# A change to a kernel

A Trainium2 kernel in Tile for eight cores. Each change is traced through the code before it is run; then its result is given, and at the end why.

## The reference

~~~python
import numpy as np
import jax
import jax.numpy as jnp
def _softmax(x, axis=-1):
    return jax.nn.softmax(x, axis=axis)
def _gelu(x):
    return jax.nn.gelu(x, approximate=True)
def _silu(x):
    return jax.nn.silu(x)
def _sigmoid(x):
    return jax.nn.sigmoid(x)
def _layernorm(x, axis=-1, eps=1e-05):
    m = jnp.mean(x, axis=axis, keepdims=True)
    v = jnp.var(x, axis=axis, keepdims=True)
    return (x - m) / jnp.sqrt(v + eps)
def _scatter_add(tgt, idx, src, axis=0):
    return tgt.at[idx].add(src)
def _segment_sum(src, seg, n):
    return jax.ops.segment_sum(src, seg, n)
kernel_name = 'mk_adj_resnorm_d4_adj_r2_f84c0d'
def setup_float32(seed: int=0):
    np.random.seed(seed)
    _w = jnp.asarray
    def _rec_inputs():
        import jax
        import jax.numpy as jnp
        _gk = jax.random.key(0)
        x = -0.0005207 + 1.001 * jax.random.normal(jax.random.fold_in(_gk, 1), (4096, 128), jnp.float32)
        _a = jax.random.bernoulli(jax.random.fold_in(_gk, 2), 0.00390625, (4096, 4096))
        _a = jnp.logical_or(_a, jnp.eye(4096, dtype=bool))
        _af = _a.astype(jnp.float32)
        _af = _af * jax.random.uniform(jax.random.fold_in(_gk, 3), (4096, 4096), jnp.float32, 0.05, 0.00012207)
        adj = _af
        return (x, adj)
    x, adj = _rec_inputs()
    def _L0_gnn_setup():
        import jax, jax.numpy as jnp
        import numpy as np
        N_NODES = 4096
        D_FEAT = 128
        key = jax.random.key(0)
        k1, k2, k3, k4, k5 = jax.random.split(key, 5)
        X = jax.random.normal(k1, (N_NODES, D_FEAT), dtype=jnp.float32)
        A_hat = jax.random.uniform(k2, (N_NODES, N_NODES), dtype=jnp.float32) / N_NODES
        w_global = jax.random.uniform(k3, (1,), dtype=jnp.float32)
        w_local = jax.random.uniform(k4, (N_NODES,), dtype=jnp.float32)
        W_agg = jax.random.normal(k5, (D_FEAT, D_FEAT), dtype=jnp.float32) / np.sqrt(D_FEAT)
        return {'X': X, 'A_hat': A_hat, 'w_global': w_global, 'w_local': w_local, 'W_agg': W_agg}
    _L0_gnn_all = _L0_gnn_setup()
    _L0_gnn_in = {k: v for k, v in _L0_gnn_all.items() if k in ('w_global', 'w_local', 'W_agg')}
    del _L0_gnn_all
    def _L1_gnn_setup():
        import jax, jax.numpy as jnp
        import numpy as np
        N = 4096
        D = 128
        DENSITY = 0.02
        key = jax.random.key(0)
        k1, k2, k3, k4 = jax.random.split(key, 4)
        inputs = jax.random.normal(k1, (N, D), dtype=jnp.float32)
        vals = jax.random.uniform(k2, (N, N), dtype=jnp.float32, minval=0.1, maxval=1.0)
        mask = jax.random.uniform(k3, (N, N), dtype=jnp.float32) < DENSITY
        adj = jnp.where(mask, vals, 0.0)
        H_v = 0.1 * jax.random.normal(k4, (D, 1), dtype=jnp.float32)
        return {'inputs': inputs, 'adj': adj, 'H_v': H_v}
    _L1_gnn_all = _L1_gnn_setup()
    _L1_gnn_in = {k: v for k, v in _L1_gnn_all.items() if k in ('H_v',)}
    del _L1_gnn_all
    def _L2_gnn_setup():
        import jax, jax.numpy as jnp
        import numpy as np
        N = 10000
        D = 128
        F = 128
        K = F // 8
        key = jax.random.key(0)
        k1, k2, k3, k4, k5 = jax.random.split(key, 5)
        h = jax.random.normal(k1, (N, D), dtype=jnp.float32)
        adj = jax.random.uniform(k2, (N, N), dtype=jnp.float32)
        W1 = jax.random.normal(k3, (D, K), dtype=jnp.float32) * 0.05
        W2 = jax.random.normal(k4, (K, D, F), dtype=jnp.float32) * 0.05
        b = jax.random.normal(k5, (K, F), dtype=jnp.float32) * 0.05
        return {'h': h, 'adj': adj, 'W1': W1, 'W2': W2, 'b': b}
    _L2_gnn_all = _L2_gnn_setup()
    _L2_gnn_in = {k: v for k, v in _L2_gnn_all.items() if k in ('W1', 'W2', 'b')}
    del _L2_gnn_all
    def _L3_gnn_setup():
        import jax, jax.numpy as jnp
        import numpy as np
        N_NODES = 8192
        D_FEAT = 128
        key = jax.random.key(0)
        k1, k2, k3 = jax.random.split(key, 3)
        x = jax.random.normal(k1, (N_NODES, D_FEAT), dtype=jnp.float32)
        adj_matrix = jax.random.uniform(k2, (N_NODES, N_NODES), dtype=jnp.float32) / N_NODES
        W = jax.random.normal(k3, (D_FEAT, D_FEAT), dtype=jnp.float32) / np.sqrt(D_FEAT)
        b = jnp.zeros((D_FEAT,), dtype=jnp.float32)
        return {'x': x, 'adj_matrix': adj_matrix, 'W': W, 'b': b}
    _L3_gnn_all = _L3_gnn_setup()
    _L3_gnn_in = {k: v for k, v in _L3_gnn_all.items() if k in ('W', 'b')}
    del _L3_gnn_all
    return {'x': x, 'adj': adj, 'L0_gnn_w_global': _L0_gnn_in['w_global'], 'L0_gnn_w_local': _L0_gnn_in['w_local'], 'L0_gnn_W_agg': _L0_gnn_in['W_agg'], 'L1_gnn_H_v': _L1_gnn_in['H_v'], 'L2_gnn_W1': _L2_gnn_in['W1'], 'L2_gnn_W2': _L2_gnn_in['W2'], 'L2_gnn_b': _L2_gnn_in['b'], 'L3_gnn_W': _L3_gnn_in['W'], 'L3_gnn_b': _L3_gnn_in['b']}
def reference_float32(x, adj, L0_gnn_w_global, L0_gnn_w_local, L0_gnn_W_agg, L1_gnn_H_v, L2_gnn_W1, L2_gnn_W2, L2_gnn_b, L3_gnn_W, L3_gnn_b):
    import jax
    import jax.numpy as jnp
    def _L0_gnn_ref(X, A_hat, w_global, w_local, W_agg):
        import jax, jax.numpy as jnp
        import numpy as np
        N_NODES = 4096
        D_FEAT = 128
        agg = jax.nn.relu(A_hat @ X @ W_agg)
        s = (jax.nn.sigmoid(w_global) * jax.nn.sigmoid(w_local))[:, None]
        return s * agg + X - s * X
    def _L1_gnn_ref(inputs, adj, H_v):
        import jax, jax.numpy as jnp
        import numpy as np
        N = 4096
        D = 128
        DENSITY = 0.02
        scores = jnp.squeeze(inputs @ H_v, -1)
        mask = adj != 0.0
        logits = adj * scores[None, :]
        neg = jnp.asarray(jnp.finfo(logits.dtype).min, logits.dtype)
        logits = jnp.where(mask, logits, neg)
        m = jnp.max(logits, axis=1, keepdims=True)
        e = jnp.where(mask, jnp.exp(logits - m), 0.0)
        s = jnp.sum(e, axis=1, keepdims=True)
        weights = e / jnp.where(s > 0, s, 1.0)
        return weights @ inputs
    def _L2_gnn_ref(h, adj, W1, W2, b):
        import jax, jax.numpy as jnp
        import numpy as np
        N = 10000
        D = 128
        F = 128
        K = F // 8
        node = h @ W1
        hw = jnp.einsum('nc,kcf->nkf', h, W2)
        x = jnp.einsum('nk,nkf->nf', node, hw)
        x = adj @ x
        x = x + node @ b
        return jax.nn.relu(x)
    def _L3_gnn_ref(x, adj_matrix, W, b):
        import jax, jax.numpy as jnp
        import numpy as np
        N_NODES = 8192
        D_FEAT = 128
        h = jnp.einsum('nd,ed->ne', x, W) + b
        return jnp.matmul(adj_matrix, h)
    x = _layernorm(x + _L0_gnn_ref(x, adj, L0_gnn_w_global, L0_gnn_w_local, L0_gnn_W_agg), axis=-1)
    x = _layernorm(x + _L1_gnn_ref(x, adj, L1_gnn_H_v), axis=-1)
    x = _layernorm(x + _L2_gnn_ref(x, adj, L2_gnn_W1, L2_gnn_W2, L2_gnn_b), axis=-1)
    x = _layernorm(x + _L3_gnn_ref(x, adj, L3_gnn_W, L3_gnn_b), axis=-1)
    return x
_drawn_inputs = setup_float32
def setup_float32(seed=0):
    import zlib
    import numpy as np
    out = dict(_drawn_inputs(seed))
    spreads = {'L3_gnn_b': (0.0, 0.1)}
    factors = {'L0_gnn_w_local': 8.0, 'L1_gnn_H_v': 4.178}
    for name, (base, spread) in spreads.items():
        noise = np.random.default_rng([zlib.crc32(name.encode()), seed]).standard_normal(out[name].shape)
        drawn = base * np.exp(spread * noise) if base else spread * noise
        out[name] = jnp.asarray(drawn.astype(out[name].dtype))
    for name, factor in factors.items():
        out[name] = (out[name] * factor).astype(out[name].dtype)
    return out
def setup_inputs():
    return {k: jnp.asarray(v).astype(jnp.bfloat16) for k, v in setup_float32(0).items()}
def reference(**inputs):
    out = reference_float32(**{k: v.astype(jnp.float32) for k, v in inputs.items()})
    return jax.tree.map(lambda v: v.astype(jnp.bfloat16), out)
~~~

## The kernel

This version passes the check below. Lines that stand in the diff are not repeated here, as marked.

~~~python
import concourse.bass as bass
from concourse import mybir
from concourse.masks import make_identity
AF = mybir.ActivationFunctionType
OP = mybir.AluOpType
AX = mybir.AxisListType
ET = mybir.EngineType
BF = mybir.dt.bfloat16
F32 = mybir.dt.float32
U16 = mybir.dt.uint16
# ... lines 11 to 19 stand in the diff
def kernel(tc, ins, outs):
    nc = tc.nc
    pid = nc.sync.partition_id()
    with tc.sbuf_pool(name="const", bufs=1) as cp, tc.sbuf_pool(name="work", bufs=1) as wk, \
            tc.psum_pool(name="psum", bufs=1) as pp:
        with tc.manual_schedule():
            body(tc, nc, pid, ins, outs, cp, wk, pp)
def body(tc, nc, pid, ins, outs, cp, wk, pp):
    x, adj, out = ins["x"], ins["adj"], outs[0]
    act, dve, pool, pe, sp = nc.scalar, nc.vector, nc.gpsimd, nc.tensor, nc.sync
    A = cp.tile([128, 8, 4, 512], BF, name="A")
    AT = cp.tile([128, 32, 512], BF, name="AT")
    MK = cp.tile([128, 2, 32, 256], BF, name="MK")
    ZE = cp.tile([128, 2, 32, 256], BF, name="ZE")
    xs = cp.tile([128, 16, 2, 128], BF, name="xs")
    xo = cp.tile([128, 4, 128], BF, name="xo")
    sc_all = cp.tile([128, 8, 4], F32, name="sc_all")
    x1_all = cp.tile([128, 2, 8, 2, 129], BF, name="x1_all")
    z_all = cp.tile([128, 2, 8, 2, 129], BF, name="z_all")
    def as_rows(t):
        return t[:].rearrange("p h r q f -> p (h r q f)")[:, 0:4096].rearrange(
            "p (h r q f) -> p h r q f", h=2, r=8, q=2)
    x3_all, o_all = as_rows(x1_all), as_rows(z_all)
# ... lines 43 to 51 stand in the diff
    b2 = cp.tile([16, 128], BF, name="b2")
    w3 = cp.tile([128, 128], BF, name="w3")
    hb = cp.tile([128, 128], BF, name="hb")
# ... lines 55 to 75 stand in the diff
    load_x(8, 12)
    load_a(4)
    load_x(12, 16)
    sp.dma_start(out=xo[:].rearrange("p (h q) f -> p h q f", h=2),
                 in_=x[bass.ds(pid * 512, 512), :].rearrange("(h p q) f -> p h q f", h=2, q=2))
    load_a(5)
    sp.dma_start(out=wagg[:], in_=ins["L0_gnn_W_agg"][:, :])
    sp.dma_start(out=hb[:], in_=ins["L1_gnn_H_v"][:, :].rearrange("f o -> (o f)").partition_broadcast(128))
    load_a(6)
    load_a(7)
    sp.dma_start(out=w3[:], in_=ins["L3_gnn_W"][:, :])
    sp.dma_start(out=w1[:], in_=ins["L2_gnn_W1"][:, :])
    sp.dma_start(out=b2[:], in_=ins["L2_gnn_b"][:, :])
    sp.dma_start(out=b3[:], in_=ins["L3_gnn_b"][:].partition_broadcast(128))
    sp.dma_start(out=w2[:], in_=ins["L2_gnn_W2"].rearrange("k c f -> c k f"))
    idb = cp.tile([128, 128], BF, name="idb")
# ... lines 92 to 110 stand in the diff
        sems = iter(cc.sems)
        def send(dst, src, pat=GATHER):
            sem = next(sems)
            inc = cc.remote_dma_broadcast_einops(dst, src, remote_sem=sem, repeat=pat)
            return lambda: cc.wait_inc(sem, inc, acquire=[dst])
        sg = wk.tile([128, 5], F32, name="sg")
        s = wk.tile([128, 4], F32, name="s")
        s2 = wk.tile([128, 4], F32, name="s2")
        hc = wk.tile([128, 128], F32, name="hc")
        hm = wk.tile([128, 1], F32, name="hm")
# ... lines 121 to 129 stand in the diff
            for q in range(2):
                for b in range(4):
                    pe.transpose(p[:, q, b, :], A[:, u // 2, b, 256 * (u % 2) + q:256 * (u % 2) + 256:2], idb[:])
            dst = AT[:, 2 * u:2 * u + 2, :].rearrange("p k (b i) -> p k b i", b=4)
            if u < 15:
                act.copy(dst, p[:])
            else:
                act.copy(dst[:, 0], p[:, 0])
                dve.tensor_copy(dst[:, 1], p[:, 1])
        def layer0(u):
            for q in range(2):
# ... lines 141 to 166 stand in the diff
            if u >= 2:
# ... lines 168 to 182 stand in the diff
                dve.tensor_scalar(hc[:], hb[:], hm[:, 0:1], None, OP.subtract)
                for b in range(4):
                    pool.tensor_scalar(base[:, b], xo[:, b], s2[:, b:b + 1], 0.0, OP.mult, OP.add)
        layer0(14)
        layer0(15)
        pa = [bank(1 + h, [128, 2, 128], F32, f"pa{h}") for h in range(2)]
        for h in range(2):
            cols = slice(256 * h, 256 * h + 256)
            dve.tensor_tensor(gb[:, cols], g[:, cols], sB[:, cols], OP.mult)
            for q in range(2):
                b = 2 * h + q
                pe.matmul(pa[h][:, q], lhsT=gb[:, b * 128:(b + 1) * 128], rhs=wagg[:],
                          start=(q == 0), stop=True, skip_group_check=True)
        for h in range(2):
            dve.scalar_tensor_tensor(y[:, 2 * h:2 * h + 2], pa[h][:], 0.0, base[:, 2 * h:2 * h + 2], OP.max, OP.add)
        def ln_stats(y, bs, name):
            n = len(bs)
            st = wk.tile([128, n, 6], F32, name=name + "st")
            mv = wk.tile([128, n, 2], F32, name=name + "mv")
            rs = wk.tile([128, n], F32, name=name + "rs")
            nm = wk.tile([128, n], F32, name=name + "nm")
            for i, b in enumerate(bs):
                dve.bn_stats(st[:, i], y[:, b])
            for i in range(n):
                dve.bn_aggr(mv[:, i], st[:, i])
            return mv, rs, nm
        def ln_rstd(mv, rs):
            act.activation(rs[:], mv[:, :, 1], AF.Ln, bias=epst[:, 0:1])
            act.activation(rs[:], rs[:], AF.Exp, scale=-0.5)
        def ln_shift(mv, rs, nm):
            dve.scalar_tensor_tensor(nm[:], mv[:, :, 0], -1.0, rs[:], OP.mult, OP.mult)
        def ln_apply(dst, y, bs, rs, nm, engines):
            for i, b in enumerate(bs):
                e = engines[i]
                if e == "a":
                    act.activation(dst(b), y[:, b], AF.Identity, scale=rs[:, i:i + 1], bias=nm[:, i:i + 1])
                else:
                    eng = dve if e == "v" else pool
# ... lines 221 to 248 stand in the diff
        x3f = x1f
        ob = wk.tile([128, 4, 128], BF, name="ob")
        y2 = wk.tile([128, 4, 128], F32, name="y2")
        y3 = y4 = y2
        rec = wk.tile([128, 4], F32, name="rec")
        nT = wk.tile([16, 512], BF, name="nT")
        x2T = wk.tile([128, 512], BF, name="x2T")
# ... lines 256 to 318 stand in the diff
                mrow = fb.tile([128, 4], F32, name="mrow")
                dgt = fb.tile([128, 128], F32, name="dgt")
                rm = fb.tile([128, 4], F32, name="rm")
                ef = fb.tile([128, 4, 128], BF, name="ef")
                eT = fb.tile([128, 4, 128], BF, name="eT")
                xs32 = xs[:].rearrange("p u q f -> p (u q f)").bitcast(F32)
                acc = xs32[:, 0:516].rearrange("p (b f) -> p b f", b=4)
                zf = xs32[:, 516:1028].rearrange("p (b f) -> p b f", b=4)
                pen = xs32[:, 1028:1540].rearrange("p (b f) -> p b f", b=4)
                sP = bank(4, [128, 128], F32, "sP")
                tP = bank(5, [128, 4, 128], BF, "tP")
                oP = [bank(6 + h, [128, 2, 256], F32, f"oP{h}") for h in range(2)]
                A6 = A[:].rearrange("p r b (h c q) -> p r b h c q", h=2, q=2)
                def true_logits(r, b):
                    dve.tensor_scalar(dgt[:], idf[:], sc_all[:, bass.ds(r, 1), b], None, OP.mult)
                    pe.matmul(sP[:], lhsT=ones[:], rhs=dgt[:], start=True, stop=True)
                    a = A6[:, bass.ds(r, 1), :, b // 2, :, b % 2].rearrange("p r b c -> p (r b) c")
                    dve.tensor_scalar(pen, a, 0.0, -3e38, OP.is_equal, OP.mult)
                    for i in range(4):
                        dve.tensor_tensor(zf[:, i], a[:, i], sP[:], OP.mult)
                    dve.tensor_tensor(zf, zf, pen, OP.add)
                dve.memset(mrow[:], -1e38)
                dve.memset(acc, 0.0)
                with tc.For_i(0, 8, 1) as r:
                    for b in range(4):
                        true_logits(r, b)
                        dve.tensor_reduce(rm[:], zf, AX.X, OP.max)
                        dve.tensor_tensor(mrow[:], mrow[:], rm[:], OP.max)
                dve.tensor_scalar(mrow[:], mrow[:], -1.0, None, OP.mult)
                with tc.For_i(0, 8, 1) as r:
                    for b in range(4):
                        true_logits(r, b)
                        for i in range(4):
                            act.activation(ef[:, i], zf[:, i], AF.Exp, bias=mrow[:, i:i + 1])
                            pe.transpose(tP[:, i], ef[:, i], idb[:])
                        dve.tensor_copy(eT[:], tP[:])
                        xv = x1_all[:, b // 2, bass.ds(r, 1), b % 2, :].rearrange("p r f -> p (r f)")
                        for i in range(4):
                            pe.matmul(oP[i // 2][:, i % 2, 0:129], lhsT=eT[:, i], rhs=xv,
                                      start=(i % 2 == 0), stop=True, skip_group_check=True)
                        for h in range(2):
                            dve.tensor_tensor(acc[:, 2 * h:2 * h + 2], acc[:, 2 * h:2 * h + 2], oP[h][:, :, 0:129], OP.add)
# ... lines 361 to 496 stand in the diff
        w_x3 = []
        for h in range(2):
            bs = (2 * h, 2 * h + 1)
            dve.scalar_tensor_tensor(y3[:, 2 * h:2 * h + 2], acc2[h][:, :, 0:128], 0.0,
                                     x2f[:, 2 * h:2 * h + 2], OP.max, OP.add)
            mv, rs, nm = ln_stats(y3, bs, f"l2{h}")
            ln_rstd(mv, rs)
            ln_shift(mv, rs, nm)
            ln_apply(lambda b: x3b[:, b], y3, bs, rs, nm, "va")
            w_x3.append(send(x3_all[:, h], x3b[:, 2 * h:2 * h + 2]))
            dve.tensor_copy(rsum[:, 2 * h:2 * h + 2], acc2[h][:, :, 128])
            ln_apply(lambda b: x3f[:, b], y3, bs, rs, nm, "pp")
        for w in w_x3:
            w()
        for b in ball:
            dve.scalar_tensor_tensor(base3[:, b], b3[:], rsum[:, b:b + 1], x3f[:, b], OP.mult, OP.add)
        g3 = [bank(4 + h, [128, 256], F32, f"g3{h}") for h in range(2)]
        def spmm3(jh, ih):
            for r in range(8):
                for qj in range(2):
                    t = 4 * r + 2 * jh + qj
                    pe.matmul(g3[ih][:], lhsT=x3_all[:, jh, r, qj, :], rhs=AT[:, t, 256 * ih:256 * ih + 256],
                              start=(jh == 0 and r == 0 and qj == 0), stop=(jh == 1 and r == 7 and qj == 1))
        spmm3(0, 0)
        spmm3(0, 1)
        spmm3(1, 0)
        outr = out.rearrange("(r h p q) f -> h p r q f", r=8, h=2, q=2)
        w_o = []
        for h in range(2):
            bs = (2 * h, 2 * h + 1)
            cols = slice(256 * h, 256 * h + 256)
            dve.tensor_copy(yb[:, cols], g3[h][:])
            if h == 0:
                spmm3(1, 1)
            p4 = bank(6 + h, [128, 2, 128], F32, f"p4{h}")
            for q in range(2):
                b = 2 * h + q
                pe.matmul(p4[:, q], lhsT=yb[:, b * 128:(b + 1) * 128], rhs=w3T[:],
                          start=(q == 0), stop=True, skip_group_check=True)
            dve.tensor_tensor(y4[:, 2 * h:2 * h + 2], p4[:], base3[:, 2 * h:2 * h + 2], OP.add)
            mv, rs, nm = ln_stats(y4, bs, f"l3{h}")
            ln_rstd(mv, rs)
            ln_shift(mv, rs, nm)
            ln_apply(lambda b: ob[:, b], y4, bs, rs, nm, "va")
            w_o.append(send(o_all[:, h], ob[:, 2 * h:2 * h + 2]))
        for h in range(2):
            w_o[h]()
            sp.dma_start(out=outr[h], in_=o_all[:, h])
~~~

## The check

Each version is built for the chip and then run in the instruction-level simulator with its race detector on. The run must end, and the outputs must be finite and agree with the reference within bounds. A version can fail by a data race, a semaphore race, a deadlock, NaN or inf, wrong values, a read of memory that it has not written, or a refusal by the build. The simulator fills memory that was never written with NaN and refuses most reads of bytes that still belong to an earlier tile. Tile gives a tile its slot at its first write; tiles of one tag take their slots in the order in which the code first writes them, while other ready work may be reordered; a deadlock over slots is found when the kernel is built.

## Change 1, to the kernel above

~~~diff
--- before.py
+++ after.py
@@ -11,9 +11,10 @@
 I32 = mybir.dt.int32
 EPS = 1e-5
 RING = ("core_a", "core_b", "hbm")
-SAFE_LOGIT = 6.0
-MUL, SUB = (3, 4, 5), (0, 1, 2, 6, 7)
-POOL_SLOTS = (7, 10, 11, 15, 18, 19, 22, 23, 26, 27, 30, 31)
+SUM_LO, SUM_HI = 0.007, 8000.0
+POOL_MUL = ((0, 1, 2), (0, 1, 2))
+DVE_MUL = ((), (3, 4))
+SPLIT_Z = (6, 7)
 GATHER = "R p q f -> S p R q f"
 def input_shard_spec():
     return {"adj": (RING, None), "L0_gnn_w_local": (RING,)}
@@ -43,9 +44,7 @@
     scr = ZE[:, 1].rearrange("p t i -> p (t i)")
     scf32 = scr.bitcast(F32)
     base = scf32[:, 0:512].rearrange("p (b f) -> p b f", b=4)
-    dg = scf32[:, 512:1024].rearrange("p (b f) -> p b f", b=4)
-    sB = scf32[:, 1024:1536]
-    mx = scr[:, 4096:6144].bitcast(U16)
+    sB = scf32[:, 512:1024]
     wagg = cp.tile([128, 128], BF, name="wagg")
     w1 = cp.tile([128, 16], BF, name="w1")
     w2 = cp.tile([128, 16, 128], BF, name="w2")
@@ -55,21 +54,27 @@
     b3 = cp.tile([128, 128], BF, name="b3")
     wl = cp.tile([128, 4], BF, name="wl")
     wg = cp.tile([128, 1], BF, name="wg")
+    wlB = cp.tile([128, 512], BF, name="wlB")
     def bank(i, shape, dt, name):
         return pp.tile(shape, dt, name=name, tag=f"b{i}")
+    act.preload_act_table_set("natural_log_exp_and_others")
     xr = x.rearrange("(u p q) f -> p u q f", u=16, q=2)
     ar = adj.rearrange("(h p q) j -> p h q j", h=2, q=2)
-    def load_a(r):
+    def load_a(r, c0=0, c1=512):
         for h in range(2):
-            sp.dma_start(out=A[:, r, 2 * h:2 * h + 2], in_=ar[:, h, :, 512 * r:512 * r + 512])
+            eng = act if h and r == 0 else sp
+            eng.dma_start(out=A[:, r, 2 * h:2 * h + 2, c0:c1], in_=ar[:, h, :, 512 * r + c0:512 * r + c1])
     def load_x(u0, u1):
         sp.dma_start(out=xs[:, u0:u1], in_=xr[:, u0:u1])
-    load_a(0)
+    load_a(0, 0, 256)
+    load_a(0, 256, 512)
+    load_x(0, 2)
     load_a(1)
-    load_x(0, 4)
+    load_x(2, 4)
     sp.dma_start(out=wl[:].rearrange("p (h q) -> p h q", h=2),
                  in_=ins["L0_gnn_w_local"].rearrange("(h p q) -> p h q", h=2, q=2))
     sp.dma_start(out=wg[:], in_=ins["L0_gnn_w_global"][:].partition_broadcast(128))
+    sp.dma_start(out=wlB[:], in_=ins["L0_gnn_w_local"][:].partition_broadcast(128))
     load_a(2)
     load_x(4, 8)
     load_a(3)
@@ -92,19 +97,17 @@
     idf = cp.tile([128, 128], F32, name="idf")
     ones = cp.tile([128, 128], F32, name="ones")
     epst = cp.tile([128, 1], F32, name="epst")
-    okv = cp.tile([128, 1], F32, name="okv")
     x1b = wk.tile([128, 4, 129], BF, name="x1b")
     zb = wk.tile([128, 4, 129], BF, name="zb")
     dve.memset(ZE[:, 0, 0:2], 0.0)
     dve.memset(ones[:], 1.0)
     dve.memset(epst[:], EPS)
-    dve.memset(okv[:], 1.0)
     make_identity(nc, idb[:])
     make_identity(nc, idf[:])
     pool.memset(x1b[:, :, 128:129], 1.0)
     pool.memset(zb[:, :, 128:129], 1.0)
     warm = bank(1, [128, 512], F32, "warm")
-    for i in range(6):
+    for i in range(5):
         pe.matmul(warm[:], lhsT=ZE[:, 0, 0, 0:128], rhs=ZE[:, 0, 0:2, :].rearrange("p t i -> p (t i)"), start=True, stop=True)
     with tc.collective(replica_groups=[list(range(8))], sems=9,
                        shared_outs=[sc_all[:], x1_all[:], z_all[:]]) as cc:
@@ -121,9 +124,6 @@
         gb = wk.tile([128, 512], BF, name="gb")
         w3T = wk.tile([128, 128], BF, name="w3T")
         y = wk.tile([128, 4, 128], F32, name="y")
-        amf = wk.tile([128, 1], F32, name="amf")
-        mx1 = wk.tile([128, 1], U16, name="mx1")
-        AU = A[:].bitcast(U16)
         g = bank(0, [128, 512], F32, "g")
         def transposes(u):
             p = bank(4 + u % 4, [128, 2, 4, 128], BF, "tp")
@@ -141,26 +141,29 @@
                 pe.matmul(g[:], lhsT=xs[:, u, q, :], rhs=AT[:, 2 * u + q, :],
                           start=(u == 0 and q == 0), stop=(u == 15 and q == 1))
         def mask(r):
-            mk = MK[:, :, 4 * r:4 * r + 4].rearrange("p h t i -> p t h i")
-            at = AT[:, 4 * r:4 * r + 4].rearrange("p t (h i) -> p t h i", h=2)
-            if r in MUL:
-                dve.tensor_scalar(mk, at, 0.0, None, OP.not_equal)
+            for h in range(2):
+                mk, at = MK[:, h, 4 * r:4 * r + 4], AT[:, 4 * r:4 * r + 4, 256 * h:256 * h + 256]
+                if r in POOL_MUL[h] + DVE_MUL[h]:
+                    dve.tensor_scalar(mk, at, 0.0, None, OP.not_equal)
+                else:
+                    dve.tensor_scalar(mk, at, 0.0, -1.0, OP.is_equal, OP.mult)
+        def sigmoids(step):
+            if step == 0:
+                dve.tensor_scalar(sg[:, 0:4], wl[:], -1.0, 87.0, OP.mult, OP.min)
+                dve.tensor_scalar(sg[:, 4:5], wg[:], -1.0, 87.0, OP.mult, OP.min)
+                dve.tensor_scalar(sB.rearrange("p (h q i) -> p h q i", h=2, q=2),
+                                  wlB[:].rearrange("p (h i q) -> p h q i", h=2, q=2), -1.0, 87.0, OP.mult, OP.min)
+            elif step == 1:
+                act.activation(sg[:], sg[:], AF.Exp)
+                act.activation(sB, sB, AF.Exp)
             else:
-                dve.tensor_scalar(mk, at, 0.0, -1.0, OP.is_equal, OP.mult)
-        def fold(r):
-            rows = lambda r: AU[:, r].rearrange("p b j -> p (b j)")
-            dve.tensor_tensor(mx, rows(0) if r == 1 else mx, rows(r), OP.max)
-        def sigmoids():
-            dve.tensor_scalar(sg[:, 0:4], wl[:], -1.0, 87.0, OP.mult, OP.min)
-            dve.tensor_scalar(sg[:, 4:5], wg[:], -1.0, 87.0, OP.mult, OP.min)
-            act.activation(sg[:], sg[:], AF.Exp)
-            dve.tensor_scalar(sg[:], sg[:], 1.0, None, OP.add)
-            dve.reciprocal(sg[:], sg[:])
-            dve.tensor_scalar(s[:], sg[:, 0:4], sg[:, 4:5], None, OP.mult)
-            dve.tensor_scalar(s2[:], s[:], -1.0, 2.0, OP.mult, OP.add)
-            for b in range(4):
-                pool.tensor_scalar(dg[:, b], idf[:], s[:, b:b + 1], 0.0, OP.mult, OP.add)
-        ps = None
+                dve.tensor_scalar(sg[:], sg[:], 1.0, None, OP.add)
+                dve.reciprocal(sg[:], sg[:])
+                dve.tensor_scalar(s[:], sg[:, 0:4], sg[:, 4:5], None, OP.mult)
+                dve.tensor_scalar(s2[:], s[:], -1.0, 2.0, OP.mult, OP.add)
+                dve.tensor_scalar(sB, sB, 1.0, None, OP.add)
+                dve.reciprocal(sB, sB)
+                dve.tensor_scalar(sB, sB, sg[:, 4:5], None, OP.mult)
         for u in range(16):
             r = u // 2
             transposes(u)
@@ -168,15 +171,8 @@
                 layer0(u - 2)
             if u % 2 == 0 and r >= 1:
                 mask(r - 1)
-            if u % 2:
-                if r >= 1:
-                    fold(r)
-            if u == 5:
-                sigmoids()
-            if u == 9:
-                ps = bank(1, [128, 512], F32, "ps")
-                pe.matmul(ps[:], lhsT=ones[:], rhs=dg.rearrange("p b i -> p (b i)"), start=True, stop=True)
-                act.copy(sB, ps[:])
+            if u in (5, 7, 9):
+                sigmoids((u - 5) // 2)
             if u == 13:
                 dve.tensor_reduce(hm[:], hb[:], AX.X, OP.add)
                 dve.tensor_scalar(hm[:], hm[:], 1.0 / 128, None, OP.mult)
@@ -221,28 +217,27 @@
                     eng.tensor_scalar(dst(b), y[:, b], rs[:, i:i + 1], nm[:, i:i + 1], OP.mult, OP.add)
         x1f = wk.tile([128, 4, 128], F32, name="x1f")
         sco = wk.tile([128, 4], F32, name="sco")
-        junk = wk.tile([128, 128], F32, name="junk")
+        junk = wk.tile([128, 4, 128], BF, name="junk")
         sraw = wk.tile([128, 4], F32, name="sraw")
         ball = (0, 1, 2, 3)
         mv0, rs0, nm0 = ln_stats(y, ball, "l0")
         ln_rstd(mv0, rs0)
         for b in range(4):
-            dve.tensor_tensor_reduce(junk[:], y[:, b], hc[:], 1.0, 0.0, OP.mult, OP.add, sraw[:, b:b + 1])
+            dve.tensor_tensor_reduce(junk[:, b], y[:, b], hc[:], 1.0, 0.0, OP.mult, OP.add, sraw[:, b:b + 1])
         dve.tensor_tensor(sco[:], sraw[:], rs0[:], OP.mult)
         w_sc = send(sc_all[:], sco[:], "R p b -> S p R b")
         ln_shift(mv0, rs0, nm0)
         ln_apply(lambda b: x1b[:, b, 0:128], y, ball, rs0, nm0, "vava")
         w_x1 = [send(x1_all[:, h], x1b[:, 2 * h:2 * h + 2]) for h in range(2)]
         mask(7)
+        for i, b in enumerate(ball):
+            pool.tensor_scalar(x1f[:, b], y[:, b], rs0[:, i:i + 1], nm0[:, i:i + 1], OP.mult, OP.add)
         w_sc()
         for w in w_x1:
             w()
         tw = bank(3, [128, 128], BF, "tw")
         pe.transpose(tw[:], w3[:], idb[:])
         act.copy(w3T[:], tw[:])
-        for w in (1024, 512, 256):
-            dve.tensor_tensor(mx[:, 0:w], mx[:, 0:w], mx[:, w:2 * w], OP.max)
-        dve.tensor_reduce(mx1[:], mx[:, 0:256], AX.X, OP.max)
         x2b = wk.tile([128, 4, 128], BF, name="x2b")
         x2f = wk.tile([128, 4, 128], F32, name="x2f")
         x3b = wk.tile([128, 4, 128], BF, name="x3b")
@@ -256,63 +251,145 @@
         yb = wk.tile([128, 512], BF, name="yb")
         base3 = wk.tile([128, 4, 128], F32, name="base3")
         rsum = wk.tile([128, 4], F32, name="rsum")
-        smx = wk.tile([128, 1], F32, name="smx")
-        bnd = wk.tile([1, 2], F32, name="bnd")
-        okf = wk.tile([1, 1], F32, name="okf")
+        okq = wk.tile([128, 2, 2], BF, name="okq")
         oki = wk.tile([1, 1], I32, name="oki")
+        u_sb = wk.tile([128, 2, 4, 256], BF, name="u_sb")
+        node = wk.tile([128, 2, 16], BF, name="node")
         scf = sc_all[:].rearrange("p r b -> p (r b)")
         num = [bank(h, [128, 2, 256], F32, f"num{h}") for h in range(2)]
         def logits(h, r):
-            cols = slice(256 * h, 256 * h + 256)
-            for b in range(4):
-                t = 4 * r + b
-                sc = scf[:, t:t + 1]
-                if t in POOL_SLOTS:
-                    pool.tensor_scalar(ZE[:, h, t], AT[:, t, cols], sc, 0.0, OP.mult, OP.add)
+            for t in range(4 * r, 4 * r + 4):
+                at = AT[:, t].rearrange("p (h i) -> p h i", h=2)
+                if r in SPLIT_Z:
+                    dve.tensor_scalar(ZE[:, h, t], at[:, h], scf[:, t:t + 1], 60.0, OP.mult, OP.min)
                 elif h == 0:
-                    dve.tensor_scalar(ZE[:, :, t], AT[:, t].rearrange("p (h i) -> p h i", h=2), sc, 60.0, OP.mult, OP.min)
+                    dve.tensor_scalar(ZE[:, :, t], at, scf[:, t:t + 1], 60.0, OP.mult, OP.min)
         def exps(h, r):
             ze = ZE[:, h, 4 * r:4 * r + 4]
             act.activation(ze, ze, AF.Exp)
-        def mul_mask(h, r):
+        def mul_mask(eng, h, r):
             ze = ZE[:, h, 4 * r:4 * r + 4]
-            dve.tensor_tensor(ze, ze, MK[:, h, 4 * r:4 * r + 4], OP.mult)
-        def attend(src, h, r):
-            for b in range(4):
+            eng.tensor_tensor(ze, ze, MK[:, h, 4 * r:4 * r + 4], OP.mult)
+        started = set()
+        def attend(src, h, rs_, stop=False):
+            for r in rs_:
+                for b in range(4):
+                    for q in range(2):
+                        pe.matmul(num[h][:, q, 0:129], lhsT=src[:, h, 4 * r + b, 128 * q:128 * q + 128],
+                                  rhs=x1_all[:, b // 2, r, b % 2, :],
+                                  start=(h not in started), stop=(stop and r == rs_[-1] and b == 3), skip_group_check=True)
+                        started.add(h)
+        def half(h):
+            return (2 * h, 2 * h + 1), slice(256 * h, 256 * h + 256)
+        ones_b = wk.tile([128, 1], BF, name="ones_b")
+        pool.memset(ones_b[:], 1.0)
+        def row_sums(h):
+            rc, sm = rec[:, 2 * h:2 * h + 2], num[h][:, :, 128]
+            dve.tensor_scalar(rc, sm, 1e-30, None, OP.max)
+            dve.reciprocal(rc, rc)
+            dve.tensor_scalar(okq[:, h], sm, SUM_LO, None, OP.is_ge)
+            dve.scalar_tensor_tensor(okq[:, h], sm, SUM_HI, okq[:, h], OP.is_le, OP.mult)
+        def count_ok(h):
+            for q in range(2):
+                pe.matmul(ck[:], lhsT=ones_b[:], rhs=okq[:, h, q:q + 1],
+                          start=(h == 0 and q == 0), stop=(h == 1 and q == 1), skip_group_check=True)
+        def residual1(h):
+            for q in range(2):
+                b = 2 * h + q
+                dve.scalar_tensor_tensor(y2[:, b], num[h][:, q, 0:128], rec[:, b:b + 1], x1f[:, b], OP.mult, OP.add)
+        def x2_t(h):
+            _, cols = half(h)
+            tp = bank(3, [128, 256], BF, "tp2")
+            for q in range(2):
+                pe.transpose(tp[:, q * 128:(q + 1) * 128], x2b[:, 2 * h + q], idb[:])
+            dve.tensor_copy(x2T[:, cols], tp[:])
+        def nodes(h):
+            _, cols = half(h)
+            nd = bank(3, [128, 2, 16], F32, "nd")
+            for q in range(2):
+                pe.matmul(nd[:, q], lhsT=x2T[:, 256 * h + 128 * q:256 * h + 128 * q + 128], rhs=w1[:],
+                          start=(q == 0), stop=True, skip_group_check=True)
+            dve.tensor_copy(node[:], nd[:])
+        spreads = {}
+        def spread(h, g):
+            nb = spreads[h, g] = bank(4 + g % 3, [128, 4, 256], BF, "nb")
+            for i in range(4):
                 for q in range(2):
-                        pe.matmul(num[h][:, q, 0:129], lhsT=src[:, h, 4 * r + b, 128 * q:128 * q + 128],
-                              rhs=x1_all[:, b // 2, r, b % 2, :],
-                              start=(src is MK and r == SUB[0] and b == 0 and q == 0),
-                              stop=(src is ZE and r == 7 and b == 3), skip_group_check=True)
-        for r in SUB:
-            attend(MK, 0, r)
+                    pe.transpose(nb[:, i, q * 128:(q + 1) * 128],
+                                 node[:, q, 4 * g + i:4 * g + i + 1].to_broadcast([128, 128]), idb[:])
+        def scale_x(h, g):
+            _, cols = half(h)
+            dve.tensor_tensor(u_sb[:, g % 2], spreads[h, g][:], x2T[:, cols].unsqueeze(1).to_broadcast([128, 4, 256]), OP.mult)
+        def contract(h, g, zp):
+            for i in range(4):
+                for q in range(2):
+                    pe.matmul(zp[:, q], lhsT=u_sb[:, g % 2, i, q * 128:(q + 1) * 128], rhs=w2[:, 4 * g + i],
+                              start=(g == 0 and i == 0 and q == 0), stop=(g == 3 and i == 3), skip_group_check=True)
+        def node_n(h):
+            _, cols = half(h)
+            np_ = bank(3, [16, 256], F32, "np")
+            pe.matmul(np_[:], lhsT=w1[:], rhs=x2T[:, cols], start=True, stop=True)
+            act.copy(nT[:, cols], np_[:])
+        for r in range(8):
+            if r >= 3:
+                attend(MK, 0, [r])
         for r in range(8):
             logits(0, r)
             exps(0, r)
-            if r == 1:
-                dve.tensor_scalar(amf[:], mx1[:], 32768.0, 1e30, OP.is_ge, OP.mult)
-                dve.tensor_tensor(amf[:], amf[:], mx1[:].bitcast(BF), OP.max)
-                dve.tensor_reduce(smx[:], scf, AX.X, OP.max, apply_absolute_value=True)
-                bp = bank(3, [1, 2, 128], F32, "bp")
-                pe.matmul(bp[:, 0], lhsT=amf[:], rhs=idf[:], start=True, stop=True, skip_group_check=True)
-                pe.matmul(bp[:, 1], lhsT=smx[:], rhs=idf[:], start=False, stop=True, skip_group_check=True)
-            if r == 3:
-                dve.tensor_reduce(bnd[:], bp[:], AX.X, OP.max)
-                dve.tensor_tensor(okf[:], bnd[:, 0:1], bnd[:, 1:2], OP.mult)
-                dve.tensor_scalar(oki[:], okf[:], SAFE_LOGIT, None, OP.is_le)
-            if r in (0, 1, 2):
-                attend(ZE, 0, r)
-            if r == 6:
-                mul_mask(0, 3)
-                attend(ZE, 0, 3)
-            if r == 7:
-                mul_mask(0, 4)
-                attend(ZE, 0, 4)
-                mul_mask(0, 5)
-                for j in (6, 5, 7):
-                    attend(ZE, 0, j)
-        for i, b in enumerate(ball):
-            pool.tensor_scalar(x1f[:, b], y[:, b], rs0[:, i:i + 1], nm0[:, i:i + 1], OP.mult, OP.add)
+        for r in POOL_MUL[0]:
+            mul_mask(pool, 0, r)
+        attend(ZE, 0, [3, 0, 4, 5, 1, 6, 2, 7], stop=True)
+        ck = bank(2, [1, 1], F32, "ck")
+        row_sums(0)
+        count_ok(0)
+        residual1(0)
+        mv, rs, nm = ln_stats(y2, (0, 1), "l10")
+        attend(MK, 1, [5, 6, 7])
+        for r in (0, 1, 2):
+            logits(1, r)
+            exps(1, r)
+        ln_rstd(mv, rs)
+        ln_shift(mv, rs, nm)
+        ln_apply(lambda b: x2b[:, b], y2, (0, 1), rs, nm, "vv")
+        for r in (3, 4, 5, 6, 7):
+            logits(1, r)
+            exps(1, r)
+        for r in POOL_MUL[1]:
+            mul_mask(pool, 1, r)
+        ln_apply(lambda b: x2f[:, b], y2, (0, 1), rs, nm, "pp")
+        x2_t(0)
+        attend(ZE, 1, [0])
+        nodes(0)
+        mul_mask(dve, 1, 3)
+        attend(ZE, 1, [3])
+        spread(0, 0)
+        spread(0, 1)
+        mul_mask(dve, 1, 4)
+        attend(ZE, 1, [1, 4])
+        scale_x(0, 0)
+        spread(0, 2)
+        spread(0, 3)
+        scale_x(0, 1)
+        attend(ZE, 1, [5])
+        zp0 = bank(7, [128, 2, 128], F32, "zp0")
+        contract(0, 0, zp0)
+        attend(ZE, 1, [6, 2, 7], stop=True)
+        row_sums(1)
+        count_ok(1)
+        residual1(1)
+        mv1, rs1, nm1 = ln_stats(y2, (2, 3), "l11")
+        dve.tensor_scalar(oki[:], ck[:], 511.5, None, OP.is_ge)
+        ln_rstd(mv1, rs1)
+        contract(0, 1, zp0)
+        scale_x(0, 2)
+        ln_shift(mv1, rs1, nm1)
+        ln_apply(lambda b: x2b[:, b], y2, (2, 3), rs1, nm1, "va")
+        scale_x(0, 3)
+        contract(0, 2, zp0)
+        contract(0, 3, zp0)
+        node_n(0)
+        dve.tensor_copy(zb[:, 0:2, 0:128], zp0[:])
+        ln_apply(lambda b: x2f[:, b], y2, (2, 3), rs1, nm1, "pp")
         ok = nc.values_load(oki[0:1, 0:1], engines=[ET.PE, ET.Activation, ET.DVE, ET.Pool, ET.SP], min_val=0, max_val=1)
         with tc.If(ok < 1):
             with tc.sbuf_pool(name="fb", bufs=1) as fb:
@@ -361,136 +438,58 @@
                 dve.tensor_scalar(mrow[:], acc[:, :, 128], 1e-30, None, OP.max)
                 dve.reciprocal(mrow[:], mrow[:])
                 for i in range(4):
-                    dve.scalar_tensor_tensor(x1f[:, i], acc[:, i, 0:128], mrow[:, i:i + 1], x1f[:, i], OP.mult, OP.add)
-                dve.memset(okv[:], 0.0)
-                dve.memset(num[0][:], 0.0)
-                dve.memset(sc_all[:], 0.0)
-                dve.memset(ZE[:], 0.0)
-        with tc.sbuf_pool(name="up", bufs=4) as up:
-            def tail1_stats(h):
-                bs = (2 * h, 2 * h + 1)
-                rc = rec[:, 2 * h:2 * h + 2]
-                dve.tensor_scalar(rc, num[h][:, :, 128], 1e-30, None, OP.max)
-                dve.reciprocal(rc, rc)
-                dve.tensor_scalar(rc, rc, okv[:, 0:1], None, OP.mult)
-                for q in range(2):
-                    b = 2 * h + q
-                    dve.scalar_tensor_tensor(y2[:, b], num[h][:, q, 0:128], rec[:, b:b + 1], x1f[:, b], OP.mult, OP.add)
-                return ln_stats(y2, bs, f"l1{h}")
-            def node_t(h):
-                cols = slice(256 * h, 256 * h + 256)
-                tp = bank(3, [128, 256], BF, "tp2")
-                for q in range(2):
-                    pe.transpose(tp[:, q * 128:(q + 1) * 128], x2b[:, 2 * h + q], idb[:])
-                dve.tensor_copy(x2T[:, cols], tp[:])
-            nbs, us = {}, {}
-            def spread(h, kp):
-                nb = nbs[h, kp] = bank(4 + kp % 3, [128, 2, 256], F32, "nb")
-                for i in range(2):
-                    k = 2 * kp + i
-                    pe.matmul(nb[:, i], lhsT=w1[:, k:k + 1].to_broadcast([128, 128]), rhs=x2T[:, 256 * h:256 * h + 256],
-                              start=(i == 0), stop=True, skip_group_check=True)
-            def scale_x(h, kp, via_act):
-                u = us[h, kp] = up.tile([128, 2, 256], BF, name="u")
-                xb = x2T[:, 256 * h:256 * h + 256].unsqueeze(1).to_broadcast([128, 2, 256])
-                src = nbs[h, kp]
-                if via_act:
-                    v = up.tile([128, 2, 256], BF, name="v")
-                    act.copy(v[:], src[:])
-                    src = v
-                dve.tensor_tensor(u[:], src[:], xb, OP.mult)
-            def contract(h, kp, zp):
-                u = us[h, kp]
-                for i in range(2):
+                    dve.scalar_tensor_tensor(y2[:, i], acc[:, i, 0:128], mrow[:, i:i + 1], x1f[:, i], OP.mult, OP.add)
+                mvf, rsf, nmf = ln_stats(y2, ball, "fb")
+                ln_rstd(mvf, rsf)
+                ln_shift(mvf, rsf, nmf)
+                ln_apply(lambda b: x2b[:, b], y2, ball, rsf, nmf, "vvvv")
+                ln_apply(lambda b: x2f[:, b], y2, ball, rsf, nmf, "vvvv")
+                x2_t(0)
+                nodes(0)
+                zpf = bank(7, [128, 2, 128], F32, "zpf")
+                for g in range(4):
+                    spread(0, g)
+                    scale_x(0, g)
+                    contract(0, g, zpf)
+                node_n(0)
+                dve.tensor_copy(zb[:, 0:2, 0:128], zpf[:])
+        wz0 = send(z_all[:, 0], zb[:, 0:2])
+        x2_t(1)
+        nodes(1)
+        zp1 = bank(2, [128, 2, 128], F32, "zp1")
+        acc2 = [bank(h, [128, 2, 256], F32, f"acc{h}") for h in range(2)]
+        def node_bias(h):
+            for q in range(2):
+                b = 2 * h + q
+                pe.matmul(acc2[h][:, q, 0:128], lhsT=nT[:, b * 128:(b + 1) * 128], rhs=b2[:],
+                          start=(q == 0), stop=False, skip_group_check=True)
+        def spmm2(jh, ih, rs_):
+            for r in rs_:
+                for qj in range(2):
+                    t = 4 * r + 2 * jh + qj
                     for q in range(2):
-                        pe.matmul(zp[:, q], lhsT=u[:, i, q * 128:(q + 1) * 128], rhs=w2[:, 2 * kp + i],
-                                  start=(kp == 0 and i == 0 and q == 0), stop=(kp == 7 and i == 1), skip_group_check=True)
-            def node_n(h):
-                cols = slice(256 * h, 256 * h + 256)
-                np_ = bank(3, [16, 256], F32, "np")
-                pe.matmul(np_[:], lhsT=w1[:], rhs=x2T[:, cols], start=True, stop=True)
-                return lambda: dve.tensor_copy(nT[:, cols], np_[:])
-            mv, rs, nm = tail1_stats(0)
-            bs = (0, 1)
-            for r in SUB:
-                attend(MK, 1, r)
-            for r in range(3):
-                logits(1, r)
-                exps(1, r)
-                attend(ZE, 1, r)
-            ln_rstd(mv, rs)
-            ln_shift(mv, rs, nm)
-            ln_apply(lambda b: x2b[:, b], y2, bs, rs, nm, "vv")
-            node_t(0)
-            zp0 = bank(7, [128, 2, 128], F32, "zp0")
-            for r in range(3, 8):
-                logits(1, r)
-                exps(1, r)
-            ln_apply(lambda b: x2f[:, b], y2, bs, rs, nm, "pp")
-            for kp in range(8):
-                spread(0, kp)
-                scale_x(0, kp, kp >= 6)
-                if kp == 1:
-                    mul_mask(1, 3)
-                    attend(ZE, 1, 3)
-                if kp == 3:
-                    mul_mask(1, 4)
-                    attend(ZE, 1, 4)
-                if kp == 5:
-                    mul_mask(1, 5)
-                    attend(ZE, 1, 5)
-                    attend(ZE, 1, 6)
-                if kp == 7:
-                    attend(ZE, 1, 7)
-                if kp >= 2:
-                    contract(0, kp - 2, zp0)
-            contract(0, 6, zp0)
-            contract(0, 7, zp0)
-            fin = node_n(0)
-            dve.tensor_copy(zb[:, 0:2, 0:128], zp0[:])
-            wz0 = send(z_all[:, 0], zb[:, 0:2])
-            fin()
-            wz0()
-            mv, rs, nm = tail1_stats(1)
-            bs = (2, 3)
-            ln_rstd(mv, rs)
-            ln_shift(mv, rs, nm)
-            ln_apply(lambda b: x2b[:, b], y2, bs, rs, nm, "va")
-            ln_apply(lambda b: x2f[:, b], y2, bs, rs, nm, "pp")
-            node_t(1)
-            zp1 = bank(2, [128, 2, 128], F32, "zp1")
-            acc2 = [bank(h, [128, 2, 256], F32, f"acc{h}") for h in range(2)]
-            def node_bias(h):
-                for q in range(2):
-                    b = 2 * h + q
-                    pe.matmul(acc2[h][:, q, 0:128], lhsT=nT[:, b * 128:(b + 1) * 128], rhs=b2[:],
-                              start=(q == 0), stop=False, skip_group_check=True)
-            def spmm2(jh, ih, rs_):
-                for r in rs_:
-                    for qj in range(2):
-                        t = 4 * r + 2 * jh + qj
-                        for q in range(2):
-                            b = 2 * ih + q
-                            pe.matmul(acc2[ih][:, q, 0:129], lhsT=AT[:, t, b * 128:(b + 1) * 128],
-                                      rhs=z_all[:, jh, r, qj, :], start=False,
-                                      stop=(jh == 1 and r == 7 and qj == 1), skip_group_check=True)
-            for kp in range(8):
-                spread(1, kp)
-                scale_x(1, kp, kp % 3 != 2)
-                if kp == 1:
-                    node_bias(0)
-                if kp >= 2:
-                    spmm2(0, 0, (kp - 2,))
-                    contract(1, kp - 2, zp1)
-            contract(1, 6, zp1)
-            contract(1, 7, zp1)
-            fin = node_n(1)
-            dve.tensor_copy(zb[:, 2:4, 0:128], zp1[:])
-            wz1 = send(z_all[:, 1], zb[:, 2:4])
-            fin()
-            wz1()
-        spmm2(0, 0, (6, 7))
+                        b = 2 * ih + q
+                        pe.matmul(acc2[ih][:, q, 0:129], lhsT=AT[:, t, b * 128:(b + 1) * 128],
+                                  rhs=z_all[:, jh, r, qj, :], start=False,
+                                  stop=(jh == 1 and r == 7 and qj == 1), skip_group_check=True)
+        wz0()
+        for g in range(4):
+            spread(1, g)
+            if g >= 2:
+                scale_x(1, g - 2)
+        scale_x(1, 2)
+        scale_x(1, 3)
+        contract(1, 0, zp1)
+        contract(1, 1, zp1)
+        node_n(1)
+        contract(1, 2, zp1)
+        contract(1, 3, zp1)
+        dve.tensor_copy(zb[:, 2:4, 0:128], zp1[:])
+        wz1 = send(z_all[:, 1], zb[:, 2:4])
+        wz1()
+        node_bias(0)
         node_bias(1)
+        spmm2(0, 0, range(8))
         spmm2(0, 1, range(8))
         spmm2(1, 0, range(8))
         spmm2(1, 1, range(8))
~~~

### Trace

Step 1. Hunks, in order.
- Constants: `SUM_LO, SUM_HI`, `POOL_MUL`, `DVE_MUL` and `SPLIT_Z` replace `SAFE_LOGIT`, `MUL`, `SUB`, `POOL_SLOTS`.
- Scratch in `ZE[:, 1]`: `dg` and `mx` go; `sB` moves to f32 columns 512:1024.
- Loads: new `wlB`, a table preload, `A[:, 0]` loaded in column halves with h=1 on the act queue, smaller `load_x` pieces.
- `okv` goes; the warm loop makes 5 trips.
- `fold` and its tiles go; `mask` works per half; `sigmoids` has three steps; the `ps` matmul goes.
- `junk` becomes BF `[128, 4, 128]`; the `x1f` write moves up.
- Attention section rewritten: `okq`, `u_sb`, `node`, `ck` (bank 2), `tp2`/`nd`/`np` (bank 3), `nb` (banks 4-6), `zp0` (bank 7).
- The fallback now finishes half 0 itself with `zpf` (bank 7). After the If, half 1 uses `zp1` (bank 2) and `acc2` (banks 0, 1).

Step 2. Is `sB` in the column order of `g`? AT columns are b = 2h+q, then i. The write view is `"p (h q i) -> p h q i"`, the read view `"p (h i q) -> p h q i"`, matching the `(h p q)` row order of `ar`. At u=5, 7, 9 the steps are 0, 1, 2. Step 2 multiplies by `sg[:, 4:5]` after that was inverted, giving sigmoid times sigmoid. `s2` exists before u=13. The f32 range 512:1024 does not meet `base` at 0:512. Correct values.

Step 3. Loads: `A[:, 0]` gets columns 0:256 and 256:512 for h=0 and 1, so all bytes are written before `transposes(0)` and `(1)`. `load_x` covers 0-2, 2-4, 4-8, 8-12, 12-16. Whether the builder knows `preload_act_table_set` is not printed; nothing speaks against it.

Step 4. Do mask kind and use agree? h=0: r=0,1,2 get `not_equal` and `mul_mask(pool, 0, r)`; r=3..7 get -1 at zeros and `attend(MK, 0, [r])`. h=1: 0,1,2 go to pool, 3,4 to dve, 5,6,7 to `attend(MK, 1, [5, 6, 7])`. ZE attends cover each r once: `[3, 0, 4, 5, 1, 6, 2, 7]`, and 0, 3, 1, 4, 5, 6, 2, 7. `logits(0, r)` fills both halves for r<6; 6 and 7 are filled per half by `SPLIT_Z`. Every ZE slot is written before its `exps`. Consistent.

Step 5. PSUM flags of `num[h]`: `started` is empty only for the first matmul (q=0), which clears the bank. The q=1 columns then find clear bits and overwrite; the Trainium skill's PSUM page gives this rule. `ck` has one start and three accumulating matmuls: 4 × 128 = 512 against `511.5`. `row_sums` reads one PSUM and one SBUF tensor. These hold.

Step 6. `junk` is BF, but the reduction lands in `sraw`, F32; `junk` is never read. No low-precision sum arises from it.

Step 7. Can banks 3-7 deadlock? Bank 3 serves `tw`, `tp2`, `nd`, `np`, each read by an act or dve copy issued before the next tile's first write. `nb` is 4 × 256 × 2 = 2048 bytes, one bank. h=0: spread g=0 (bank 4), g=1 (bank 5), `scale_x(0, 0)` reads bank 4, then g=2 (bank 6), g=3 (bank 4 again), already freed by an earlier-issued reader. h=1: g=0,1,2, then `scale_x(1, 0)` at trip g=2, then g=3 on bank 4, freed likewise. `zp0` in bank 7 is copied to `zb` before the If; `ck` is read into `oki` before `zp1`. No cycle shows.

Step 8. Does `spread` give the right numbers? `node[:, q, k:k+1].to_broadcast([128, 128])` transposed gives node[n, k] on each partition c. `nb` is BF like its input. `scale_x` multiplies by `x2T[c, n]`, and `contract` applies `w2[:, 4 * g + i]`. This is the reference's sum over k, provided each `contract(h, g)` sees the `u_sb` of its own g.

Step 9. Is that so for h=0? `u_sb` has two slots, chosen by `g % 2`. Order: scale 0 (slot 0), scale 1 (slot 1), contract 0, contract 1, scale 2 (slot 0), scale 3 (slot 1), contract 2, contract 3. Each slot is consumed before it is rewritten. The fallback does spread, scale, contract in turn, also sound.

Step 10. And for h=1? The code reads:
`if g >= 2: scale_x(1, g - 2)`, then `scale_x(1, 2)`, `scale_x(1, 3)`, then `contract(1, 0, zp1)`, `contract(1, 1, zp1)`.
By trips: g=0 and 1 only spread; g=2 spreads and writes slot 0 with group 0; g=3 spreads and writes slot 1 with group 1. Next, `scale_x(1, 2)` writes `u_sb[:, 2 % 2]`, slot 0, and `scale_x(1, 3)` slot 1. No contract for h=1 has been issued yet. `contract(1, 0)` then reads `u_sb[:, 0]`, which holds group 2 (k=8..11), and multiplies it with `w2[:, 0..3]`; `contract(1, 1)` reads group 3 with `w2[:, 4..7]`.

Could dependency tracking save it? `u_sb` is one explicit tile, not a rotated tag. The read follows the second write in program order, so the tracked edge ties the contract to that later write. The accesses are ordered, hence no race, and the bytes are initialised, hence no NaN. Groups 0 and 1 of `u` are lost on every schedule.

Step 11. How large is the error? Half of k is wrong in `zp1`, so in `zb[:, 2:4]`, sent to all cores as `z_all[:, 1]`: half of all nodes. A z entry has rms about 1.3 (node about 0.57, hw about 0.57, 16 terms), and replacing half the terms with independent products gives an error of about the same size. Each row has about 17 neighbours of weight rms 0.05, half of them wrong: about 0.05 × 1.3 × 2.9, near 0.19, before relu. Against a residual `x2f` of size 1 this leaves several percent, carried through the last two layernorms, with peaks of a few tenths. bf16 rounding is well below that.

Step 12. Remaining places. Sends still number nine: sc, two x1, two z, two x3, two o, matching `sems=9`. x3 into `x1_all` is sent only after `wz1`, which every core sends after its last x1 read. Rebinding `g` in the fallback loop comes after `layer0` and `gb` are traced. `acc2` starts with `node_bias`, `nT` being filled by both `node_n` calls. Row sums near 17 lie within 0.007..8000, so the normal path runs; the fallback would not repair half 1 either, since the faulty block follows the If.

Step 13. Forecast: the build and run should finish with no race and finite values, but the second half's layer-2 contraction uses overwritten `u_sb` slots on every schedule. The first failure is the output comparison. The doubt left is the width of the bounds, which are not printed.

Verdict before the run: it gives wrong values (chance of passing: 6 in 100).

### Result

The version gave wrong values.

~~~text
AssertionError: relative error 1.259499e-01 > 2e-2
assert 0.1259499167272643 < 0.02
~~~

## Trying a fix

Step 10 found this fault: `scale_x(1, 2)` and `scale_x(1, 3)` overwrite both `u_sb` slots before `contract(1, 0, zp1)` and `contract(1, 1, zp1)` read them. The message's 1.259499e-01 is the measured output error, and 2e-2 is the bound it exceeds.

~~~diff
--- before.py
+++ after.py
@@ -478,8 +478,8 @@
             if g >= 2:
                 scale_x(1, g - 2)
+        contract(1, 0, zp1)
         scale_x(1, 2)
+        contract(1, 1, zp1)
         scale_x(1, 3)
-        contract(1, 0, zp1)
-        contract(1, 1, zp1)
         node_n(1)
         contract(1, 2, zp1)
~~~

Each group is now contracted before its slot is rewritten: 0 before 2, and 1 before 3. The PE order of `zp1` groups stays 0, 1, 2, 3, so its start and stop flags hold. `spread(1, 3)` still follows `scale_x(1, 0)`, the reader of bank 4, and no wait cycle arises. No tile or send is added. A second numeric fault hidden by the first remains possible, but the other printed uses of `u_sb` are in order. Chance of passing: 94 in 100.

The patched version passed the check.

The pass confirms that the lost groups of half 1 were the whole of the failure that the check sees; the patched version was not run on a chip. It cures the fault, and `u_sb` keeps its two slots. It gives up issuing `scale_x(1, 2)` and `scale_x(1, 3)` ahead of the first contracts. `contract(1, g - 2)` directly after `scale_x(1, g - 2)` in the loop is another place.

## Why change 1 failed

The rule comes from the code: `u_sb` is one tile with hand-picked slots, and a read gets the last write before it in program order. Dependency tracking keeps that order; it does not restore a group already overwritten. Before the change each `kp` took a fresh `up.tile` from a pool with `bufs=4`, so its `contract` held its own tile.

On a chip, not run, the failing version's program order gives the same wrong sums: harm.

The trace in hindsight. Step 10 decided it, tracing the h=1 trips and the two overwrites; step 9 rightly cleared h=0. Recounted: four `ck` matmuls give 512 against `511.5`; `nb` fills 2048 bytes; the sends number nine; the error before relu is about 0.05 × 1.3 × 2.9, near 0.19. In step 5 `started` is not empty at the first matmul of `num[1]`, since it then holds 0; the flag is `h not in started`, so that matmul still clears its bank and the conclusion stands. In step 12 `wz1` itself sends and holds nothing: the x3 send comes later because its data rest on reads of `z_all[:, 1]`, which wait for the count.

The result settles the doubt of step 13: the bound is 2e-2 and the error 0.126. Step 11 forecast several percent; the message does not print its norm, so that size is neither confirmed nor refuted. Step 3 left `preload_act_table_set` unproved; the run reached the comparison, so the build took it. The patched version's pass shows no second fault on the path that the check runs. By step 12's estimate of the row sums that is the normal path, which leaves the fallback unrun.

To carry over. When a change replaces pool-rotated tiles with one tile indexed by `g % n`, list the writes and reads of each slot in program order for every copy of the schedule, and check that no slot is rewritten before its reader is issued.
